# A change to a kernel

A Trainium2 kernel in raw Bass. Each change is traced through the code before it is run; then its result is given, and at the end why.

## The inputs

The reference program's inputs, by name, type and shape:

~~~text
x: float32 [16, 512, 128]
adj: int32 [16, 512, 512]
L0_gnn_W: float32 [128, 128]
L0_gnn_a: float32 [1, 256]
L1_gnn_W: float32 [128, 128]
L1_gnn_a: float32 [256, 1]
L2_gnn_W_w: float32 [128, 128]
L2_gnn_W_b: float32 [128]
L2_gnn_ai_w: float32 [1, 128]
L2_gnn_ai_b: float32 [1]
L2_gnn_aj_w: float32 [1, 128]
L2_gnn_aj_b: float32 [1]
L3_gnn_adj: float32 [1]
L3_gnn_weight: float32 [4, 128, 128]
L3_gnn_bias: float32 [128]
~~~

## The kernel

This version passes the check below. Parts that the changes do not touch are left out, as marked.

~~~python
from contextlib import ExitStack
import concourse.bass as bass
from concourse import mybir
F32 = mybir.dt.float32
BF16 = mybir.dt.bfloat16
I32 = mybir.dt.int32
ALU = mybir.AluOpType
ACT = mybir.ActivationFunctionType
AX = mybir.AxisListType
P = 128
G = 16
N = 512
D = 128
C = N // P
REL = 4
EPS = 1e-5
SLOPE = 0.2
FLOOR = 1e-30
TINY = 1e-37
LAYERS = 3
S1, S2 = 129, 130
FIRST, ALL_STEPS = -4, 2 + G * (LAYERS + 1)
LAST_ATTENTION, ATTENTION_END = G * LAYERS - 4, G * LAYERS + 3
R_EIGHTY, EXPONENT, BIAS, Z, RZ, ABOVE, BELOW, HINGE, WEIGHT = range(9)
LOWEST, BIG = -430.0, 3e38
class Item:
    def __init__(self, l, g, r):
        self.l, self.g, self.r, self.b, self.m = l, g, r % 4, r % 2, g % 8
        self.done = g + (G * l + 1)
        self.of_layer = g + 1
def item(n):
    return Item(n // G, n % G, n % G) if n >= 0 else None
def build(nc, x, adj, adj_rows, w_in, w_out, a_in, b2, ab2, w3, b3, out):
    ctx = ExitStack()
    with ctx:
        def sb(name, shape, dt=F32):
            return ctx.enter_context(nc.sbuf_tensor(name, shape, dt))
        def pb(name, shape, dt=F32):
            return ctx.enter_context(nc.psum_tensor(name, shape, dt))
        sems = {}
        def sem(name):
            if name not in sems:
                sems[name] = ctx.enter_context(nc.semaphore(name))
            return sems[name]
        X = sb("X", [P, G, C, D])
        MT = sb("MT", [P, G, C, N], BF16)
# ... lines 47 to 56 left out
        h_scaled = sb("h_scaled", [P, 2, C, 132])
# ... lines 58 to 64 left out
        PT = sb("PT", [P, 2, C, N])
# ... lines 66 to 77 left out
        rstd = sb("rstd", [P, 2, C])
        neg_mean = sb("neg_mean", [P, 2, C])
        offset = sb("offset", [P, 2, C])
        elu_low_arg = sb("elu_low_arg", [P, C, D])
        split = sb("split", [P, 4, 3, C, D], BF16)
        rest = sb("rest", [P, 2, C, D])
        ident = sb("ident", [P, P])
        ones_bf = sb("ones_bf", [P, 1], BF16)
        col_sum = sb("col_sum", [P, 2, C])
        flag_own = sb("flag_own", [P, 2])
        neg_half = sb("neg_half", [P, C])
        eps_tile = sb("eps_tile", [P, C])
        minus_one = sb("minus_one", [P, C])
        minus_half = sb("minus_half", [P, 1])
        wx = sb("wx", [P, 3, 130])
        w_back = sb("w_back", [P, 3, D])
        a_cols = sb("a_cols", [P, 3, 2])
        w_rel = sb("w_rel", [P, REL, D])
        bias2 = sb("bias2", [P, 130])
        bias2_hi = sb("bias2_hi", [P, 130], BF16)
        bias2_mid = sb("bias2_mid", [P, 130], BF16)
        bias2_rest = sb("bias2_rest", [P, 130])
        bias2_parts = sb("bias2_parts", [P, 130], BF16)
        rank_one = sb("rank_one", [P, 2, P], BF16)
        bias2_col = sb("bias2_col", [P, 1])
        bias3 = sb("bias3", [P, D])
        ab2_sb = sb("ab2_sb", [P, 2])
        shift_k = sb("shift_k", [P, 5])
        b2_a = sb("b2_a", [P, 2])
        floor_col = sb("floor_col", [P, 1])
        minus_full = sb("minus_full", [P, G, C])
        big_col = sb("big_col", [P, G, C])
        flag_int = sb("flag_int", [P, 1], I32)
        xT_ps = pb("xT_ps", [P, N])
        h_ps = pb("h_ps", [P, 2, 512])
        rows_ps = pb("rows_ps", [P, N])
        o_ps = [pb(f"o_ps{b}", [P, C, 256]) for b in range(2)]
        h_all_ps = h_ps[:, :, 0:260].rearrange("p k (c w) -> p k c w", c=2)
        smax_ps, h_mean_ps = h_ps[:, 0, 260:260 + P], h_ps[:, 1, 260:260 + D]
        def h_chunk_ps(c, width):
            return h_ps[:, c // 2, (c % 2) * 130:(c % 2) * 130 + width]
        sums_ps = (xT_ps, rows_ps)
        block = ctx.enter_context(nc.Block())
        def halves_of(chunks):
            return chunks.rearrange("p (k c) w -> p k c w", k=2)
        def pipeline(slot, begin, end, items):
            for n in range(begin, end):
                slot(lambda k, n=n: item(n + k) if n + k < items else None, n)
        def last_layers(attention_slot, relation_slot):
            def slot(at, n):
                if n < ATTENTION_END:
                    attention_slot(lambda k: at(k) if at(k) and at(k).l < LAYERS else None, n)
                relation_slot(lambda k: at(k) if at(k) and at(k).l == LAYERS else None, n)
            return slot
        def halves(it):
            return it.of_layer + (G if it.l == 2 else 0)
        def settle(eng):
            eng.wait_ge(sem("ready"), 1)
        def not_binary(eng):
            eng.wait_ge(sem("flag"), 1)
            return eng.value_load(flag_int[0:1, 0:1], min_val=0, max_val=1) > 0
        @block.sync
        def _(sp):
            def load_x(it):
                sp.dma_start(X[:, it.g, :, :], x[it.g, :, :, :]).then_inc(sem(f"x_in{it.g}"), 16)
            for n in range(G):
                if n >= 2:
                    sp.wait_ge(sem(f"mask_in{n - 2}"), 16)
                load_x(item(n))
            sp.dma_start(w_rel[:, :, :], w3.rearrange("r d o -> d r o")).then_inc(sem("w_late"), 16)
            sp.dma_start(bias3[:, :], b3.partition_broadcast(P)).then_inc(sem("w_late"), 16)
            with sp.If(not_binary(sp)):
                sp.wait_ge(sem("out"), 16 * G)
                with sp.Fori(0, G) as g:
                    settle(sp)
                    sp.wait_ge(sem("re_adj_free"), g + 1)
                    sp.dma_start(adj_in[:, :, :], adj[g, :, :, :]).then_inc(sem("re_in"), 16)
                    sp.dma_start(X[:, g, :, :], x[g, :, :, :]).then_inc(sem("re_in"), 16)
                    sp.wait_ge(sem("re_x"), g * (LAYERS + 1) + (LAYERS + 1))
                    sp.dma_start(out[g, :, :, :], X[:, g, :, :]).then_inc(sem("re_out"), 16)
                sp.wait_ge(sem("re_out"), 16 * G)
        W_IN, B_IN = 16 * 3, 16 * 3
        @block.gpsimd
        def _(pool):
            pool.memset(ident[:], 0.0).then_inc(sem("ident_zero"), 1)
            pool.wait_ge(sem("ident_zero"), 1)
            pool.affine_select(out=ident[:], in_=ident[:], compare_op=ALU.not_equal, fill=1.0, base=0,
                               pattern=[[-1, P]], channel_multiplier=1).then_inc(sem("ident"), 1)
            pool.memset(neg_half[:], -0.5)
            pool.memset(eps_tile[:], EPS)
            pool.memset(minus_one[:], -1.0).then_inc(sem("pool_const"), 1)
            pool.wait_ge(sem("pool_const"), 1)
            def load_mask(it):
                pool.dma_start(MT[:, it.g, :, :], adj[it.g, :, :, :]).then_inc(sem(f"mask_in{it.g}"), 16)
            def mean(it):
                if it.l == 2:
                    if it.g >= 2:
                        pool.wait_ge(sem("y_lin"), it.of_layer - 2)
                elif it.g >= 2:
                    pool.wait_ge(sem("residual"), it.done - 2)
                pool.wait_ge(sem("h_mean"), halves(it))
                if it.l == 0:
                    pool.wait_ge(sem("empty_row"), it.of_layer)
                pool.tensor_tensor(mean_term[:, it.b, :, :],
                                   h_mean[:, it.m, :].unsqueeze(1).broadcast_to([P, C, D]),
                                   empty_row[:, it.g, :].unsqueeze(2).broadcast_to([P, C, D]),
                                   ALU.mult).then_inc(sem("mean_raw"), 1)
            def add_residual(it):
                if it.g >= 2:
                    pool.wait_ge(sem("y_sum"), it.done - 2)
                pool.wait_ge(sem(f"x_in{it.g}"), 16)
                pool.wait_ge(sem("mean_raw"), it.done)
                pool.tensor_tensor(residual[:, it.b, :, :], X[:, it.g, :, :], mean_term[:, it.b, :, :],
                                   ALU.add).then_inc(sem("residual"), 1)
            def scale_h(it):
                if it.l == 1:
                    pool.wait_ge(sem("rz_col"), it.of_layer)
                    by, first = col_tmp[:, it.b, RZ, :], 1
                else:
                    pool.wait_ge(sem("factors"), halves(it))
                    by, first = factors[:, it.b, 2, :], 0
                if it.l > 0 or it.g >= 2:
                    pool.wait_ge(sem("att"), it.done - 2)
                pool.tensor_tensor(h_scaled[:, it.b, :, first:1 + D], hx[:, it.r, :, first:1 + D],
                                   by.unsqueeze(2).broadcast_to([P, C, 1 + D - first]),
                                   ALU.mult).then_inc(sem("h_scaled"), 1)
            def find_rstd(it):
                pool.wait_ge(sem("mean_var"), it.done)
                pool.tensor_tensor(var_eps[:, it.b, :], mean_var[:, it.b, :, 1], eps_tile[:], ALU.add)\
                    .then_inc(sem("var_eps"), 1)
                pool.wait_ge(sem("var_eps"), it.done)
                pool.tensor_tensor(rstd[:, it.b, :], var_eps[:, it.b, :], neg_half[:], ALU.pow)\
                    .then_inc(sem("rstd"), 1)
            def find_offset(it):
                pool.tensor_tensor(neg_mean[:, it.b, :], mean_var[:, it.b, :, 0], minus_one[:], ALU.mult)\
                    .then_inc(sem("neg_mean"), 1)
                pool.wait_ge(sem("rstd"), it.done)
                pool.wait_ge(sem("neg_mean"), it.done)
                pool.tensor_tensor(offset[:, it.b, :], neg_mean[:, it.b, :], rstd[:, it.b, :], ALU.mult)\
                    .then_inc(sem("offset"), 1)
            def elu_low(it):
                pool.wait_ge(sem("elu_exp"), it.done - G)
                pool.tensor_tensor(elu_exp[:, :, :], elu_exp[:, :, :], X[:, it.g, :, :], ALU.add)\
                    .then_inc(sem("elu_low"), 1)
            def attention_slot(at, n):
                if at(8) and at(8).l == 0:
                    load_mask(at(8))
                if at(1) and at(1).l != 1:
                    scale_h(at(1))
                if at(-1) and at(-1).l == 1:
                    elu_low(at(-1))
                if at(-1) and at(-1).l == 0:
                    mean(at(-1))
                    add_residual(at(-1))
                if at(1) and at(1).l == 2:
                    mean(at(1))
                if at(-1) and at(-1).l == 2:
                    elu_low(at(-1))
                if at(-2):
                    find_rstd(at(-2))
                    find_offset(at(-2))
                if at(1) and at(1).l == 1:
                    scale_h(at(1))
            def relation_slot(at, n):
                if at(1):
                    it = at(1)
                    pool.wait_ge(sem("y_sum"), it.done - 2)
                    pool.wait_ge(sem("x_new"), it.done - G)
                    pool.tensor_tensor(residual[:, it.b, :, :], X[:, it.g, :, :],
                                       bias3[:, :].unsqueeze(1).broadcast_to([P, C, D]),
                                       ALU.add).then_inc(sem("residual"), 1)
                if at(-1):
                    find_rstd(at(-1))
                    find_offset(at(-1))
# ... lines 252 to 304 left out
            for g in range(8 + FIRST):
                load_mask(item(g))
            pipeline(attention_slot, FIRST, LAST_ATTENTION, G * LAYERS)
            pool.wait_ge(sem("w_late"), 32)
            pipeline(last_layers(attention_slot, relation_slot), LAST_ATTENTION, ALL_STEPS, G * (LAYERS + 1))
            with pool.If(not_binary(pool)):
                redo()
        @block.tensor
        def _(pe):
            pe.wait_ge(sem("w_in"), W_IN)
            for l in range(LAYERS):
                last = pe.matmul(xT_ps[:, 2 * l:2 * l + 2], w_back[:, l, :], a_cols[:, l, :], start=True, stop=True)
            last.then_inc(sem("wa_ps"), 1)
            pe.wait_ge(sem("ident"), 1)
            pe.wait_ge(sem("wa"), 1)
            pe.wait_ge(sem("ones"), 1)
            def transpose_x(rows):
                for c in range(C):
                    last = pe.transpose(xT_ps[:, c * P:(c + 1) * P], rows[:, c, :], ident[:])
                return last
            def next_transpose(it):
                if it.l > 0 or it.g >= 1:
                    pe.wait_ge(sem("xT"), it.done - 1)
                if it.l == 0:
                    pe.wait_ge(sem(f"x_in{it.g}"), 16)
                else:
                    pe.wait_ge(sem("x_new"), it.done - G)
                transpose_x(X[:, it.g, :, :]).then_inc(sem("xT_ps"), 1)
            def project_layer(l, b):
                for c in range(C):
                    last = pe.matmul(h_chunk_ps(c, 130), xT[:, b, c * P:(c + 1) * P], wx[:, l, :],
                                     start=True, stop=(l != 2))
                    if l == 2:
                        last = pe.matmul(h_chunk_ps(c, 130), rank_one[0:65, 0, :], bias2_parts[0:65, :],
                                         start=False, stop=True)
                if l in (0, 2):
                    last = pe.matmul(h_mean_ps, x_sum[:, b:b + 1].broadcast_to([P, P]), wx[:, l, 0:D],
                                     start=True, stop=(l != 2))
                    if l == 2:
                        last = pe.matmul(h_mean_ps, rank_one[0:65, 1, :], bias2_parts[0:65, 0:D],
                                         start=False, stop=True)
                return last
            def project(it):
                pe.wait_ge(sem("xT"), it.done)
                if it.l > 0 or it.g >= 1:
                    pe.wait_ge(sem("hx"), it.done - 1)
                    pe.wait_ge(sem("smax"), it.done - 1)
                if it.l == 2 and it.g == 0:
                    pe.wait_ge(sem("bias2_parts"), 1)
                last = project_layer(it.l, it.b)
                last.then_inc(sem("h_ps"), 1)
            def spread_max(it):
                pe.wait_ge(sem("smax_own"), it.done)
                pe.transpose(smax_ps, smax_own[:, it.b:it.b + 1].broadcast_to([P, P]), ident[:])\
                    .then_inc(sem("smax_ps"), 1)
            def spread_rows(it):
                if it.l == 1:
                    pe.wait_ge(sem("below"), it.of_layer)
                else:
                    pe.wait_ge(sem("factors"), halves(it))
                last = item(it.done - 2)
                if last and last.l == 1:
                    pe.wait_ge(sem("edge_lin"), last.of_layer * C)
                elif last:
                    pe.wait_ge(sem("PT"), last.done * C)
                for c in range(C):
                    col = col_tmp[:, it.b, BELOW, c:c + 1] if it.l == 1 else factors[:, it.b, 0, c:c + 1]
                    last = pe.transpose(rows_ps[:, c * P:(c + 1) * P], col.broadcast_to([P, P]), ident[:])
                last.then_inc(sem("rows_ps"), 1)
            def attend(it):
                pe.wait_ge(sem("PT"), it.done * C)
                pe.wait_ge(sem("h_scaled"), it.done)
                if it.done > 2 and item(it.done - 3).l == 0:
                    pe.wait_ge(sem("y_sum"), it.done - 2)
                first = 1 if it.l == 1 else 0
                for ic in range(C):
                    for jc in range(C):
                        last = pe.matmul(o_ps[it.b][:, ic, first:1 + D], PT[:, it.b, jc, ic * P:(ic + 1) * P],
                                         h_scaled[:, it.b, jc, first:1 + D], start=(jc == 0), stop=(jc == C - 1))
                last.then_inc(sem("att"), 1)
            def attention_slot(at, n):
                if at(1):
                    spread_rows(at(1))
                if at(2):
                    spread_max(at(2))
                if n == G + 2:
                    pe.wait_ge(sem("flag_own"), 1)
                    pe.wait_ge(sem("xT"), at(3).done)
                    pe.transpose(xT_ps[:, 0:P], flag_own[:, 0:1].broadcast_to([P, P]), ident[:])\
                        .then_inc(sem("flag_ps"), 1)
                    pe.wait_ge(sem("flag_max"), 1)
                if at(4):
                    next_transpose(at(4))
                if at(3):
                    project(at(3))
                if n == -1:
                    pe.wait_ge(sem("b_in"), B_IN)
                    pe.matmul(o_ps[1][:, 0, 0:2], bias2_col[:, 0:1].broadcast_to([P, P]), a_cols[:, 2, :],
                              start=True, stop=True).then_inc(sem("b2_ps"), 1)
                if at(0):
                    attend(at(0))
            def gather(it):
                pe.wait_ge(sem("split"), it.of_layer)
                if it.g == 0:
                    pe.wait_ge(sem("xT"), G * LAYERS)
                elif it.g == 1:
                    pe.wait_ge(sem("PT"), G * LAYERS * C)
                else:
                    pe.wait_ge(sem("sum_taken"), it.of_layer - 2)
                for jc in range(C):
                    for part in range(3):
                        last = pe.matmul(sums_ps[it.b][:], split[:, it.r, part, jc, :], MT[:, it.g, jc, :],
                                         start=(jc == 0 and part == 0), stop=(jc == C - 1 and part == 2))
                last.then_inc(sem("sums"), 1)
            def project_sum(it):
                pe.wait_ge(sem("sum_taken"), it.of_layer)
                if it.g < 2:
                    pe.wait_ge(sem("y_lin"), G - 1 + it.g)
                else:
                    pe.wait_ge(sem("y_sum"), it.done - 2)
                for c in range(C):
                    last = pe.matmul(o_ps[it.b][:, c, 1:1 + D], xT[:, it.b, c * P:(c + 1) * P], w_rel[:, 0, :],
                                     start=True, stop=True)
                last.then_inc(sem("att"), 1)
            def relation_slot(at, n):
                if at(1):
                    gather(at(1))
                if at(0):
                    project_sum(at(0))
            def redo():
                with pe.Fori(0, G) as g:
                    for l in range(LAYERS):
                        k = g * LAYERS + (l + 1)
                        pe.wait_ge(sem("re_x_cur"), g * (LAYERS + 1) + (l + 1))
                        transpose_x(x_cur).then_inc(sem("re_xT_ps"), 1)
                        pe.wait_ge(sem("re_xT"), g * (LAYERS + 1) + (l + 1))
                        last = project_layer(l, 0)
                        last.then_inc(sem("re_h_ps"), 1)
                        pe.wait_ge(sem("re_own"), k)
# ... lines 444 to 483 left out
        def _(act):
# ... lines 485 to 494 left out
            act.wait_ge(sem("ones"), 1)
            def take_xT(it):
                act.wait_ge(sem("xT_ps"), it.done)
                if it.l > 0 or it.g >= 2:
                    act.wait_ge(sem("h_ps"), it.done - 2)
                extra = dict(accum_out=x_sum[:, it.b:it.b + 1]) if it.l in (0, 2) else {}
                act.activation(xT[:, it.b, :], xT_ps[:], ACT.Copy, **extra).then_inc(sem("xT"), 1)
            def take_h(it):
                act.wait_ge(sem("h_ps"), it.done)
                if it.l in (0, 2):
                    if it.l > 0 or it.g >= 8:
                        act.wait_ge(sem("mean_raw"), halves(it) - 8)
                    act.activation(h_mean[:, it.m, :], h_mean_ps, ACT.Copy,
                                   scale=1.0 / N).then_inc(sem("h_mean"), 1)
                act.copy(halves_of(hx[:, it.r, :, 1:131]), h_all_ps).then_inc(sem("hx"), 1)
            def node_factors(it):
                act.wait_ge(sem("smax"), it.done)
                act.activation(shifts[:, it.b, :], shift_k[:, 0:3], ACT.Copy, scale=smax[:, it.b:it.b + 1])\
                    .then_inc(sem("shifts"), 1)
                act.wait_ge(sem("shifts"), halves(it))
                if it.l > 0 or it.g >= 2:
                    act.wait_ge(sem("PT"), (it.done - 2) * C)
                    act.wait_ge(sem("h_scaled"), it.done - 2)
                raw = factors_raw[:, it.b, :, :]
                act.activation(raw[:, 0, :], hx[:, it.r, :, S1], ACT.Relu, scale=1 - SLOPE,
                               bias=shifts[:, it.b, 0:1])
                act.activation(raw[:, 1, :], hx[:, it.r, :, S2], ACT.Exp, scale=1 - SLOPE,
                               bias=shifts[:, it.b, 1:2])
                act.activation(raw[:, 2, :], hx[:, it.r, :, S2], ACT.Exp, scale=SLOPE,
                               bias=shifts[:, it.b, 2:3]).then_inc(sem("factors_raw"), 1)
                act.wait_ge(sem("factors_raw"), halves(it))
                act.activation(factors[:, it.b, 0, :], raw[:, 0, :], ACT.Exp, scale=-1.0)
                act.activation(factors[:, it.b, 1:3, :], raw[:, 1:3, :], ACT.Identity, bias=floor_col[:, 0:1])\
                    .then_inc(sem("factors"), 1)
            def column_hinge(it):
                act.wait_ge(sem("above"), it.of_layer)
                act.activation(col_tmp[:, it.b, HINGE, :], col_tmp[:, it.b, ABOVE, :], ACT.Exp, scale=SLOPE - 1)\
                    .then_inc(sem("hinge"), 1)
            def take_rows(it):
                act.wait_ge(sem("rows_ps"), it.done)
                if it.g >= 1:
                    act.wait_ge(sem("edge_lin"), (it.of_layer - 1) * C)
                act.activation(q_rows[:, :], rows_ps[:], ACT.Exp, scale=SLOPE)
                act.activation(rows_ps[:], rows_ps[:], ACT.Exp).then_inc(sem("rows_taken"), 1)
            def elu(it):
                if it.l > 1 or it.g >= 1:
                    act.wait_ge(sem("elu_exp"), it.done - (G + 1))
                if it.l == 1:
                    act.wait_ge(sem("att"), it.done)
                    lin_ps = o_ps[it.b][:, :, 1:1 + D]
                    act.activation(elu_low_arg[:, :, :], lin_ps, ACT.Relu, scale=-1.0)\
                        .then_inc(sem("elu_low_arg"), 1)
                else:
                    act.wait_ge(sem("y_lin"), it.of_layer)
                    act.activation(elu_low_arg[:, :, :], lin[:, it.b, :, :], ACT.Relu, scale=-1.0)\
                        .then_inc(sem("elu_low_arg"), 1)
                if it.done > G + 1:
                    act.wait_ge(sem("y_sum"), it.done - 1)
                act.wait_ge(sem("elu_low_arg"), it.done - G)
                act.activation(elu_exp[:, :, :], elu_low_arg[:, :, :], ACT.Exp, scale=-1.0)\
                    .then_inc(sem("elu_exp"), 1)
            def normalize(b, g, offset_sem, done, name):
                act.wait_ge(offset_sem, done)
                for c in range(C):
                    last = act.activation(X[:, g, c, :], y[:, b, c, :], ACT.Identity, bias=offset[:, b, c:c + 1],
                                          scale=rstd[:, b, c:c + 1])
                last.then_inc(sem(name), 1)
            def take_norm(it):
                normalize(it.b, it.g, sem("offset"), it.done, "x_new")
            def flag(it):
                act.wait_ge(sem(f"mask_in{it.g}"), 16)
                if it.g >= 1:
                    act.wait_ge(sem("flag_sum"), it.of_layer - 1)
                act.activation(square_out[:, :], MT[:, it.g, :, :].rearrange("p c i -> p (c i)"), ACT.Square,
                               bias=minus_half[:, 0:1], accum_out=flag_sum[:, it.g, :])\
                    .then_inc(sem("flag_sum"), 1)
            def attention_slot(at, n):
                if at(1) and at(1).l == 1:
                    take_rows(at(1))
                if at(-1) and at(-1).l == 1:
                    elu(at(-1))
                if at(2) and at(2).l in (0, 2):
                    node_factors(at(2))
                if at(2) and at(2).l == 1:
                    column_hinge(at(2))
                if at(-1) and at(-1).l == 2:
                    elu(at(-1))
                if at(-3) and at(-3).l != 1:
                    take_norm(at(-3))
                if at(-2) and at(-2).l == 1:
                    take_norm(at(-2))
                if at(3):
                    take_h(at(3))
                if at(4):
                    take_xT(at(4))
                if n == -1:
                    act.wait_ge(sem("b2_ps"), 1)
                    act.copy(b2_a[:, :], o_ps[1][:, 0, 0:2]).then_inc(sem("b2_a"), 1)
                if at(0) and at(0).l == 0:
                    flag(at(0))
            def relation_slot(at, n):
                if at(3):
                    it = at(3)
                    act.wait_ge(sem("split_rest"), it.of_layer)
                    act.copy(split[:, it.r, 1, :, :], rest[:, it.b, :, :]).then_inc(sem("split_mid"), 1)
                if at(4):
                    it = at(4)
                    act.wait_ge(sem("x_new"), it.done - G)
                    if it.g >= 4:
                        act.wait_ge(sem("sums"), it.of_layer - 4)
                    act.copy(split[:, it.r, 0, :, :], X[:, it.g, :, :]).then_inc(sem("split_hi"), 1)
                if at(1):
                    it = at(1)
                    act.wait_ge(sem("sums"), it.of_layer)
                    if it.g >= 2:
                        act.wait_ge(sem("att"), it.done - 2)
                    act.copy(xT[:, it.b, :], sums_ps[it.b][:]).then_inc(sem("sum_taken"), 1)
                if at(-2):
                    it = at(-2)
                    take_norm(it)
                    act.wait_ge(sem("x_new"), it.done)
                    act.dma_start(out[it.g, :, :, :], X[:, it.g, :, :]).then_inc(sem("out"), 16)
            def redo():
                with act.Fori(0, G) as g:
                    for l in range(LAYERS):
                        k = g * LAYERS + (l + 1)
                        act.wait_ge(sem("re_xT_ps"), g * (LAYERS + 1) + (l + 1))
                        act.activation(xT[:, 0, :], xT_ps[:], ACT.Copy, accum_out=x_sum[:, 0:1])\
                            .then_inc(sem("re_xT"), 1)
                        act.wait_ge(sem("re_h_ps"), k)
                        if l != 1:
                            act.activation(h_mean[:, 0, :], h_mean_ps, ACT.Copy,
                                           scale=1.0 / N).then_inc(sem("re_h_mean"), 1)
                        act.copy(halves_of(hx[:, 0, :, 1:131]), h_all_ps).then_inc(sem("re_hx"), 1)
                        act.wait_ge(sem("re_smax"), k)
                        k0 = 3 if l == 1 else 0
                        act.activation(shifts[:, 0, 0:3 if l != 1 else 2], shift_k[:, k0:5 if l == 1 else 3], ACT.Copy,
                                       scale=smax[:, 0:1]).then_inc(sem("re_shifts"), 1)
                        act.wait_ge(sem("re_shifts"), k)
                        if l == 1:
                            act.activation(col_tmp[:, 0, EXPONENT, :], hx[:, 0, :, S2], ACT.Relu, scale=1 - SLOPE,
                                           bias=shifts[:, 0, 0:1]).then_inc(sem("re_terms"), 1)
                            act.wait_ge(sem("re_rows"), k)
                            act.activation(q_rows[:, :], rows_ps[:], ACT.Copy, scale=SLOPE)\
                                .then_inc(sem("re_rows_taken"), 1)
                            for c in range(C):
                                act.wait_ge(sem("re_edge_lin"), g * C + (c + 1))
                                act.activation(edge[:, c, :], edge[:, c, :], ACT.Exp, bias=col_tmp[:, 0, BIAS, c:c + 1],
                                               scale=col_full[:, 0, c:c + 1]).then_inc(sem("re_edge"), 1)
                        else:
                            raw = factors_raw[:, 0, :, :]
                            act.activation(raw[:, 0, :], hx[:, 0, :, S1], ACT.Relu, scale=1 - SLOPE,
                                           bias=shifts[:, 0, 0:1])
                            act.activation(raw[:, 1, :], hx[:, 0, :, S2], ACT.Exp, scale=1 - SLOPE,
                                           bias=shifts[:, 0, 1:2])
                            act.activation(raw[:, 2, :], hx[:, 0, :, S2], ACT.Exp, scale=SLOPE,
                                           bias=shifts[:, 0, 2:3]).then_inc(sem("re_raw"), 1)
                            act.wait_ge(sem("re_raw"), g * 2 + (1 if l == 0 else 2))
                            act.activation(factors[:, 0, 0, :], raw[:, 0, :], ACT.Exp, scale=-1.0)
                            act.activation(factors[:, 0, 1:3, :], raw[:, 1:3, :], ACT.Identity, bias=floor_col[:, 0:1])\
                                .then_inc(sem("re_terms"), 1)
# ... lines 656 to 677 left out
            def redo_norm(g, k):
                settle(act)
                act.wait_ge(sem("re_offset"), k)
                for c in range(C):
                    last = act.activation(X[:, g, c, :], y[:, 0, c, :], ACT.Identity, bias=offset[:, 0, c:c + 1],
                                          scale=rstd[:, 0, c:c + 1])
                last.then_inc(sem("re_x"), 1)
# ... lines 685 to 690 left out
        def _(dve):
# ... lines 692 to 700 left out
            def split_bias2():
                dve.wait_ge(sem("b2_a"), 1)
                dve.tensor_tensor(bias2[:, D:D + 2], b2_a[:, :], ab2_sb[:, :], ALU.add).then_inc(sem("bias2"), 1)
                dve.wait_ge(sem("bias2"), 1)
                dve.tensor_copy(bias2_hi[:, :], bias2[:, :]).then_inc(sem("bias2"), 1)
                dve.wait_ge(sem("bias2"), 2)
                dve.tensor_copy(bias2_parts[0:1, :], bias2_hi[0:1, :])
                dve.tensor_tensor(bias2_rest[:, :], bias2[:, :], bias2_hi[:, :], ALU.subtract)\
                    .then_inc(sem("bias2"), 1)
                dve.wait_ge(sem("bias2"), 3)
                dve.tensor_copy(bias2_mid[:, :], bias2_rest[:, :]).then_inc(sem("bias2"), 1)
                dve.wait_ge(sem("bias2"), 4)
                dve.tensor_copy(bias2_parts[32:33, :], bias2_mid[32:33, :])
                dve.tensor_tensor(bias2_parts[64:65, :], bias2_rest[64:65, :], bias2_mid[64:65, :], ALU.subtract)\
                    .then_inc(sem("bias2_parts"), 1)
            def own_max(it):
                dve.wait_ge(sem("hx"), it.done)
                s = S1 if it.l == 1 else S2
                dve.tensor_reduce(smax_own[:, it.b:it.b + 1], hx[:, it.r, :, s], AX.X, ALU.max)\
                    .then_inc(sem("smax_own"), 1)
            def take_max(it):
                dve.wait_ge(sem("smax_ps"), it.done)
                dve.tensor_reduce(smax[:, it.b:it.b + 1], smax_ps, AX.X, ALU.max).then_inc(sem("smax"), 1)
            def node_terms(it):
                dve.wait_ge(sem("smax"), it.done)
                if it.g >= 2:
                    dve.wait_ge(sem("rows_ps"), it.done - 2)
                dve.tensor_scalar(col_tmp[:, it.b, BELOW, :], hx[:, it.r, :, S1], smax[:, it.b:it.b + 1], LOWEST,
                                  ALU.subtract, ALU.max).then_inc(sem("below"), 1)
                dve.tensor_scalar(col_tmp[:, it.b, ABOVE, :], hx[:, it.r, :, S2], smax[:, it.b:it.b + 1], 0.0,
                                  ALU.add, ALU.max).then_inc(sem("above"), 1)
            def column_weight(it):
                dve.wait_ge(sem("hinge"), it.of_layer)
                dve.wait_ge(sem("big_col"), it.of_layer)
                dve.tensor_tensor(col_tmp[:, it.b, WEIGHT, :], col_tmp[:, it.b, HINGE, :], big_col[:, it.g, :],
                                  ALU.max).then_inc(sem("col_weight"), 1)
            def edges(it):
                dve.wait_ge(sem("rows_taken"), it.of_layer)
                dve.wait_ge(sem("col_weight"), it.of_layer)
                for c in range(C):
                    dve.scalar_tensor_tensor(out=edge[:, c, :], in0=q_rows[:, :],
                                             scalar=col_tmp[:, it.b, WEIGHT, c:c + 1], in1=rows_ps[:],
                                             op0=ALU.mult, op1=ALU.max).then_inc(sem("edge_lin"), 1)
            def weights(it, cs):
                if cs[0] == 0:
                    if it.l > 0 or it.g >= 2:
                        dve.wait_ge(sem("att"), it.done - 2)
                    if it.l != 1:
                        dve.wait_ge(sem("rows_ps"), it.done)
                    if it.l == 0:
                        dve.wait_ge(sem(f"mask_in{it.g}"), 16)
                for c in cs:
                    m = MT[:, it.g, c, :]
                    if it.l == 1:
                        dve.wait_ge(sem("edge_lin"), it.g * C + (c + 1))
                        dve.scalar_tensor_tensor(out=PT[:, it.b, c, :], in0=m, scalar=empty_col[:, it.g, c:c + 1],
                                                 in1=edge[:, c, :], op0=ALU.max, op1=ALU.min,
                                                 accum_out=col_tmp[:, it.b, Z, c:c + 1]).then_inc(sem("PT"), 1)
                    else:
                        extra = dict(accum_out=col_sum[:, it.b, c:c + 1]) if it.l == 0 else {}
                        dve.scalar_tensor_tensor(out=PT[:, it.b, c, :], in0=rows_ps[:],
                                                 scalar=factors[:, it.b, 1, c:c + 1], in1=m, op0=ALU.max,
                                                 op1=ALU.mult, **extra).then_inc(sem("PT"), 1)
            def find_empty_columns(it):
                dve.wait_ge(sem("PT"), it.done * C)
                dve.tensor_scalar(empty_col[:, it.g, :], col_sum[:, it.b, :], 0.0, None, ALU.is_equal)\
                    .then_inc(sem("empty_col"), 1)
                dve.tensor_scalar(big_col[:, it.g, :], col_sum[:, it.b, :], 0.0, BIG, ALU.is_equal, ALU.mult)\
                    .then_inc(sem("big_col"), 1)
            def column_sums(it):
                dve.wait_ge(sem("PT"), it.done * C)
                z = col_tmp[:, it.b, Z, :]
                dve.tensor_scalar(z, z, TINY, None, ALU.max).then_inc(sem("z_col"), 1)
            def column_factors(it):
                dve.wait_ge(sem("z_col"), it.of_layer)
                dve.reciprocal(col_tmp[:, it.b, RZ, :], col_tmp[:, it.b, Z, :]).then_inc(sem("rz_col"), 1)
            def row_sums(it):
                dve.wait_ge(sem("att"), it.done)
                if it.l == 0:
                    dve.tensor_scalar(empty_row[:, it.g, :], o_ps[it.b][:, :, 0], 0.0, None, ALU.is_equal)\
                        .then_inc(sem("empty_row"), 1)
                dve.tensor_scalar(z_row[:, it.b, :], o_ps[it.b][:, :, 0], TINY, None, ALU.max)\
                    .then_inc(sem("z_row"), 1)
            def row_factors(it):
                dve.wait_ge(sem("z_row"), halves(it))
                dve.reciprocal(rz_row[:, it.b, :], z_row[:, it.b, :]).then_inc(sem("rz_row"), 1)
            def take_out(it):
                o = o_ps[it.b]
                if it.l not in (0, 2):
                    dve.wait_ge(sem("att"), it.done)
                if it.l == 2:
                    dve.wait_ge(sem("y_sum"), it.done - 2)
                elif it.l > 0 or it.g >= 2:
                    dve.wait_ge(sem("x_new"), it.done - 2)
                if it.l in (0, 2):
                    dve.wait_ge(sem("rz_row"), halves(it))
                    if it.l == 0:
                        dve.wait_ge(sem("residual"), it.done)
                    else:
                        dve.wait_ge(sem("mean_raw"), halves(it))
                    add, to = (residual, y) if it.l == 0 else (mean_term, lin)
                    for c in range(C):
                        last = dve.scalar_tensor_tensor(out=to[:, it.b, c, :], in0=o[:, c, 1:1 + D],
                                                        scalar=rz_row[:, it.b, c:c + 1], in1=add[:, it.b, c, :],
                                                        op0=ALU.mult, op1=ALU.add)
                    last.then_inc(sem("y_sum" if it.l == 0 else "y_lin"), 1)
                else:
                    dve.wait_ge(sem("residual"), it.of_layer + G)
                    dve.tensor_tensor(y[:, it.b, :, :], o[:, :, 1:1 + D], residual[:, it.b, :, :],
                                      ALU.add).then_inc(sem("y_sum"), 1)
            def add_elu(it):
                dve.wait_ge(sem("elu_low"), it.done - G)
                dve.wait_ge(sem("x_new"), it.done - 2)
                high = o_ps[it.b][:, :, 1:1 + D] if it.l == 1 else lin[:, it.b, :, :]
                dve.scalar_tensor_tensor(out=y[:, it.b, :, :], in0=high, scalar=0.0,
                                         in1=elu_exp[:, :, :], op0=ALU.max, op1=ALU.add).then_inc(sem("y_sum"), 1)
            def moments(b, y_sem, stats_sem, done):
                dve.wait_ge(y_sem, done)
                for c in range(C):
                    last = dve.bn_stats(stats[:, c, :], y[:, b, c, :])
                last.then_inc(stats_sem, 1)
            def mean_and_variance(b, stats_sem, done, name):
                settle(dve)
                dve.wait_ge(stats_sem, done)
                for c in range(C):
                    last = dve.bn_aggr(mean_var[:, b, c, :], stats[:, c, :])
                last.then_inc(sem(name), 1)
            def finish(it):
                if it.l > 0 or it.g >= 1:
                    dve.wait_ge(sem("mean_var"), it.done - 1)
                moments(it.b, sem("y_sum"), sem("stats"), it.done)
            def aggregate(it):
                mean_and_variance(it.b, sem("stats"), it.done, "mean_var")
            def attention_slot(at, n):
                if n == 0:
                    split_bias2()
                if at(-1) and at(-1).l in (0, 2):
                    row_sums(at(-1))
                if at(2):
                    take_max(at(2))
                if at(-1) and at(-1).l in (0, 2):
                    row_factors(at(-1))
                if at(1) and at(1).l == 1:
                    edges(at(1))
                if at(2) and at(2).l == 1:
                    node_terms(at(2))
                if at(-2) and at(-2).l == 0:
                    take_out(at(-2))
                if at(-1) and at(-1).l == 2:
                    take_out(at(-1))
                if at(-2) and at(-2).l == 2:
                    add_elu(at(-2))
                if at(-2) and at(-2).l != 1:
                    finish(at(-2))
                if at(1):
                    weights(at(1), (0, 1))
                if at(-2) and at(-2).l != 1:
                    aggregate(at(-2))
                if at(-1) and at(-1).l == 1:
                    add_elu(at(-1))
                if at(-1) and at(-1).l == 1:
                    finish(at(-1))
                if at(1):
                    weights(at(1), (2, 3))
                if at(3):
                    own_max(at(3))
                if at(1) and at(1).l == 1:
                    column_sums(at(1))
                if at(-1) and at(-1).l == 1:
                    aggregate(at(-1))
                if at(1) and at(1).l == 0:
                    find_empty_columns(at(1))
                if at(2) and at(2).l == 1:
                    column_weight(at(2))
                if at(1) and at(1).l == 1:
                    column_factors(at(1))
                if n == G + 1:
                    dve.wait_ge(sem("flag_sum"), G)
                    dve.tensor_reduce(flag_own[:, 0:1], flag_sum[:, :, 0], AX.X, ALU.max).then_inc(sem("flag_own"), 1)
                    dve.wait_ge(sem("flag_ps"), 1)
                    dve.tensor_reduce(flag_own[:, 1:2], xT_ps[:, 0:P], AX.X, ALU.max).then_inc(sem("flag_max"), 1)
                    dve.wait_ge(sem("flag_max"), 1)
                    dve.tensor_scalar(flag_int[:, :], flag_own[:, 1:2], 0.25 * C * N, None, ALU.is_gt)\
                        .then_inc(sem("flag"), 1)
            def relation_slot(at, n):
                if at(-1):
                    take_out(at(-1))
                    finish(at(-1))
                if at(3):
                    it = at(3)
                    dve.wait_ge(sem("split_mid"), it.of_layer)
                    dve.tensor_tensor(split[:, it.r, 2, :, :], rest[:, it.b, :, :], split[:, it.r, 1, :, :],
                                      ALU.subtract).then_inc(sem("split"), 1)
                if at(4):
                    it = at(4)
                    dve.wait_ge(sem("split_hi"), it.of_layer)
                    if it.g >= 2:
                        dve.wait_ge(sem("split"), it.of_layer - 2)
                    dve.tensor_tensor(rest[:, it.b, :, :], X[:, it.g, :, :], split[:, it.r, 0, :, :], ALU.subtract)\
                        .then_inc(sem("split_rest"), 1)
                if at(-1):
                    aggregate(at(-1))
            def redo():
                dve.sem_inc(sem("re_adj_free"), 1)
                with dve.Fori(0, G) as g:
                    dve.wait_ge(sem("re_in"), g * 32 + 32)
                    for l in range(LAYERS):
                        k = g * LAYERS + (l + 1)
                        k_outer = g * 2 + (1 if l == 0 else 2)
                        if l == 0:
                            dve.tensor_scalar(MT[:, g, :, :], adj_in[:, :, :], 0, None, ALU.not_equal)\
                                .then_inc(sem("re_mask"), 1)
                            dve.wait_ge(sem("re_mask"), g * 2 + 1)
                        if l == 1:
                            positive = square_out[:, :].rearrange("p (c i) -> p c i", c=C)
                            dve.tensor_scalar(positive, adj_in[:, :, :], 0, None, ALU.is_gt)\
                                .then_inc(sem("re_mask"), 1)
                            dve.wait_ge(sem("re_mask"), g * 2 + 2)
                            dve.tensor_scalar(MT[:, g, :, :], positive, 1.0, None, ALU.mult).then_inc(sem("re_positive"), 1)
                            dve.tensor_reduce(col_sum[:, 0, :], positive, AX.X, ALU.add)\
                                .then_inc(sem("re_col_sum"), 1)
                            dve.wait_ge(sem("re_positive"), g + 1)
                            dve.wait_ge(sem("re_col_sum"), g + 1)
                            dve.tensor_scalar(empty_col[:, 0, :], col_sum[:, 0, :], 0.0, None, ALU.is_equal)\
                                .then_inc(sem("re_empty_col"), 1)
                            dve.wait_ge(sem("re_empty_col"), g + 1)
                            dve.tensor_scalar(minus_full[:, 0, :], empty_col[:, 0, :], -1.0, None, ALU.add)
                            dve.tensor_scalar(col_full[:, 0, :], empty_col[:, 0, :], -1.0, 1.0, ALU.mult, ALU.add)\
                                .then_inc(sem("re_col_full"), 1)
                            dve.wait_ge(sem("re_col_full"), g + 1)
                        dve.wait_ge(sem("re_hx"), k)
                        if l == 1:
                            dve.tensor_scalar(col_tmp[:, 0, R_EIGHTY, :], hx[:, 0, :, S2], 1 - SLOPE, None,
                                              ALU.mult).then_inc(sem("re_r_eighty"), 1)
                        dve.tensor_reduce(smax_own[:, 0:1], hx[:, 0, :, S1 if l == 1 else S2], AX.X, ALU.max)\
                            .then_inc(sem("re_own"), 1)
                        dve.wait_ge(sem("re_max_ps"), k)
                        dve.tensor_reduce(smax[:, 0:1], smax_ps, AX.X, ALU.max).then_inc(sem("re_smax"), 1)
                        if l == 1:
                            redo_columns(g, k)
                        else:
                            dve.wait_ge(sem("re_rows"), k)
                            for c in range(C):
# ... lines 944 to 1013 left out
            def redo_moments(k):
                moments(0, sem("re_y"), sem("re_stats"), k)
                mean_and_variance(0, sem("re_stats"), k, "re_mean_var")
# ... lines 1017 to 1020 left out
def kernel(x, adj, L0_gnn_W, L0_gnn_a, L1_gnn_W, L1_gnn_a, L2_gnn_W_w, L2_gnn_W_b, L2_gnn_ai_w, L2_gnn_ai_b,
# ... lines 1022 to 1041 left out
    args = [nc.dram_tensor(name, a.shape, mybir.dt.from_np(a.dtype), kind="ExternalInput").ap()
            for name, a in arrays.items()]
    out = nc.dram_tensor("out", (G, P, C, D), F32, kind="ExternalOutput").ap()
# ... lines 1045 to 1048 left out
~~~

## The check

Each version is built for the chip and then run in the instruction-level simulator with its race detector on. The run must end, and the outputs must be finite and agree with the reference within bounds. A version can fail by a data race, a semaphore race, a deadlock, NaN or inf, wrong values, a read of memory that it has not written, or a refusal by the build. The simulator fills memory that was never written with NaN and refuses most reads of bytes that still belong to an earlier tile.

## Change 1, to the kernel above

~~~diff
--- before.py
+++ after.py
@@ -141,8 +141,8 @@
             def load_x(it):
                 sp.dma_start(X[:, it.g, :, :], x[it.g, :, :, :]).then_inc(sem(f"x_in{it.g}"), 16)
             for n in range(G):
-                if n >= 2:
-                    sp.wait_ge(sem(f"mask_in{n - 2}"), 16)
+                if n >= 4:
+                    sp.wait_ge(sem(f"mask_in{n - 3}"), 16)
                 load_x(item(n))
             sp.dma_start(w_rel[:, :, :], w3.rearrange("r d o -> d r o")).then_inc(sem("w_late"), 16)
             sp.dma_start(bias3[:, :], b3.partition_broadcast(P)).then_inc(sem("w_late"), 16)
@@ -374,7 +374,7 @@
             def attend(it):
                 pe.wait_ge(sem("PT"), it.done * C)
                 pe.wait_ge(sem("h_scaled"), it.done)
-                if it.done > 2 and item(it.done - 3).l == 0:
+                if it.done > 2 and item(it.done - 3).l < 2:
                     pe.wait_ge(sem("y_sum"), it.done - 2)
                 first = 1 if it.l == 1 else 0
                 for ic in range(C):
@@ -568,6 +568,11 @@
                 act.activation(square_out[:, :], MT[:, it.g, :, :].rearrange("p c i -> p (c i)"), ACT.Square,
                                bias=minus_half[:, 0:1], accum_out=flag_sum[:, it.g, :])\
                     .then_inc(sem("flag_sum"), 1)
+            def take_next(at):
+                if at(3):
+                    take_h(at(3))
+                if at(4):
+                    take_xT(at(4))
             def attention_slot(at, n):
                 if at(1) and at(1).l == 1:
                     take_rows(at(1))
@@ -575,18 +580,19 @@
                     elu(at(-1))
                 if at(2) and at(2).l in (0, 2):
                     node_factors(at(2))
-                if at(2) and at(2).l == 1:
-                    column_hinge(at(2))
                 if at(-1) and at(-1).l == 2:
                     elu(at(-1))
+                in_column_layer = at(1) and at(1).l == 1
+                if in_column_layer:
+                    take_next(at)
                 if at(-3) and at(-3).l != 1:
                     take_norm(at(-3))
                 if at(-2) and at(-2).l == 1:
                     take_norm(at(-2))
-                if at(3):
-                    take_h(at(3))
-                if at(4):
-                    take_xT(at(4))
+                if not in_column_layer:
+                    take_next(at)
+                if at(2) and at(2).l == 1:
+                    column_hinge(at(2))
                 if n == -1:
                     act.wait_ge(sem("b2_ps"), 1)
                     act.copy(b2_a[:, :], o_ps[1][:, 0, 0:2]).then_inc(sem("b2_a"), 1)
@@ -832,11 +838,11 @@
             def aggregate(it):
                 mean_and_variance(it.b, sem("stats"), it.done, "mean_var")
             def attention_slot(at, n):
-                if n == 0:
+                if n == 8:
                     split_bias2()
                 if at(-1) and at(-1).l in (0, 2):
                     row_sums(at(-1))
-                if at(2):
+                if at(2) and not (at(2).l == 1 and at(0).l == 1):
                     take_max(at(2))
                 if at(-1) and at(-1).l in (0, 2):
                     row_factors(at(-1))
@@ -844,6 +850,8 @@
                     edges(at(1))
                 if at(2) and at(2).l == 1:
                     node_terms(at(2))
+                if at(3) and at(1) and at(1).l == 1:
+                    own_max(at(3))
                 if at(-2) and at(-2).l == 0:
                     take_out(at(-2))
                 if at(-1) and at(-1).l == 2:
@@ -856,24 +864,24 @@
                     weights(at(1), (0, 1))
                 if at(-2) and at(-2).l != 1:
                     aggregate(at(-2))
-                if at(-1) and at(-1).l == 1:
-                    add_elu(at(-1))
-                if at(-1) and at(-1).l == 1:
-                    finish(at(-1))
                 if at(1):
                     weights(at(1), (2, 3))
-                if at(3):
+                if at(3) and not (at(1) and at(1).l == 1):
                     own_max(at(3))
                 if at(1) and at(1).l == 1:
                     column_sums(at(1))
-                if at(-1) and at(-1).l == 1:
-                    aggregate(at(-1))
                 if at(1) and at(1).l == 0:
                     find_empty_columns(at(1))
                 if at(2) and at(2).l == 1:
                     column_weight(at(2))
                 if at(1) and at(1).l == 1:
                     column_factors(at(1))
+                if at(3) and at(3).l == 1 and at(1).l == 1:
+                    take_max(at(3))
+                if at(-1) and at(-1).l == 1:
+                    add_elu(at(-1))
+                    finish(at(-1))
+                    aggregate(at(-1))
                 if n == G + 1:
                     dve.wait_ge(sem("flag_sum"), G)
                     dve.tensor_reduce(flag_own[:, 0:1], flag_sum[:, :, 0], AX.X, ALU.max).then_inc(sem("flag_own"), 1)
~~~

### Trace

1. The diff, in order.
 - `load_x` loop: the throttle becomes `n >= 4` on `mask_in{n - 3}`. Touches `X` and the `x_in` semaphores.
 - `attend`: its `y_sum` wait now covers `item(it.done - 3).l < 2`. Touches `o_ps`.
 - ACT: `take_next` holds `take_h`/`take_xT`. When `at(1).l == 1` it runs before `take_norm`, otherwise after. `column_hinge` goes after both.
 - DVE: `split_bias2` moves from slot 0 to slot 8.
 - DVE: in the column layer `take_max` moves from the start of slot n+1 (`at(2)`) to late in slot n (`at(3)`). Touches `smax`, `smax_ps`.
 - DVE: `own_max` moves ahead of the weights when `at(1).l == 1`. Touches `smax_own`, `hx`.
 - DVE: for l == 1, `add_elu`, `finish` and `aggregate` move behind `weights (2,3)` and the column work. Touches `y`, `stats`, `mean_var`, `o_ps`.

2. X loads. x4 waits for mask 1, x15 for mask 12; x2 and x3 wait for nothing. Each load writes its own `X[:, g]` and its own semaphore. Pool issues masks 0 to 3 up front and mask g in slot g-8; x_in g is first needed by the transpose in slot g-4. The gate asks for an older mask than before, so it is looser. Closed.

3. Is every `take_max` run exactly once? Slot n runs item n+3 late if items n+3 and n+1 are both layer 1; slot n+1 skips the same item under the same test.
 - Item 17: slot 15, early, since `at(0)` is 15 (layer 0).
 - Item 18: end of slot 15; skipped in slot 16.
 - Item 31: end of slot 28; skipped in slot 29.
 - Item 32: slot 30, early.
 The order is ascending and each `smax` count is met once. The `own_max` conditions are complements. For negative items, `at(1)` is None and the `and` short-circuits.

4. Can the late `take_max(n+3)` deadlock? It needs `spread_max(n+3)`, in PE slot n+1, behind `spread_rows(n+2)`. That needs `below` of n+2 and `edge_lin` of n+1, both from earlier in DVE slot n. PE must first finish slot n:
 - `project(n+3)` needs `smax` of n+2, from the end of DVE slot n-1.
 - `attend(n)` needs PT(n) from slot n-1, `h_scaled(n)` from Pool slot n-1, and `y_sum >= n-1`.
 With n = 20, item 18's `add_elu` ran in DVE slot 19. With n = 17, item 15's `take_out` is in slot 17, ahead of the late `take_max(20)`. No edge points forward.

5. Can the early `own_max(n+3)` deadlock? It needs `take_h(n+3)` in ACT slot n, after `take_rows(n+1)` and `elu(n-1)`. `edges(n+1)`, ahead of it on DVE, needs that same `take_rows`. `elu(n-1)` needs `att` of n-1 (PE slot n-1) and `y_sum >= n-1` (item n-2, DVE slot n-1). `project(n+3)` stands before `attend(n)` in PE slot n, so slots 15 to 17, where `take_out` follows `own_max`, hold no cycle. In slot 30 `node_factors(32)` also precedes `take_h`; it needs `smax` of 32 (start of DVE slot 30), PT of item 30 (slot 29) and `h_scaled` of item 30. Closed.

6. The flag exchange. DVE slot 17 runs `take_max(20)`, `add_elu(16)` and `aggregate(16)`, then waits for `flag_ps`. PE slot 18 does `spread_rows(19)` and `spread_max(20)` before it waits for `flag_own`, so `take_max(20)` is served first. PE also needs `xT` of item 21, which ACT takes in slot 17. ACT slot 18 waits for `xT_ps` of 22 before its `take_norm` calls, but DVE slot 17 needs only `x_new >= 15`, item 14, normalized in ACT slot 17. The loop opens.

7. Does the earlier `take_h` overwrite live `hx`? `take_h(n+3)` reuses the slot of n-1. Its wait on `h_ps` of n+3 follows PE's `attend(n-1)`, which waited for `h_scaled` of n-1 and PT of n-1. At n = 16, with no `elu(15)`, the same PE chain covers item 15. `take_xT` keeps its `h_ps` wait. `smax(n+3)` replaces item n+1, whose reader `node_terms(n+1)` ran in DVE slot n-1. `smax_own(n+3)` follows `take_max(n+1)`, which waited for the transpose. Bank 0 of `h_ps`: `project` waits for both `hx` and `smax`. Closed.

8. `o_ps` reuse after `add_elu` moves. Formerly `add_elu(n-2)` preceded the second half of `weights(n)` in slot n-1, so `PT` carried the order. Now `weights(n)` can finish first. The widened wait gives item 20 `y_sum >= 19`, item 18's `add_elu`. Items 32 and 33 wait for 31 and 32, since items 30 and 31 have l == 1. ACT's reader `elu` precedes `add_elu` through `elu_low`. The wait replaces the lost order exactly.

9. `y`, `stats`, `mean_var`. In slot 17, `finish(15)` and `aggregate(15)` come first; `finish(16)` waits for `mean_var >= 16`. `y_sum` order stays 15, then 16. `add_elu(n-1)` waits `x_new >= n-2`, so Pool's reads of `mean_var` for n-3 are over before `aggregate(n-1)` writes. `take_norm(n-2)` in ACT slot n needs `mean_var` from DVE slot n-1, so `column_hinge(n+2)`, now behind it, still reaches `column_weight(n+2)` in DVE slot n. At n = 16 ACT normalizes item 13, with its moments from slot 15. `HINGE` reuse is ordered by `above`, produced after the older `column_weight`.

10. `split_bias2` in slot 8. Its first wait, on `b2_a` in slot 0, also ordered ACT's copy from `o_ps[1]` before `PT` of item 1, hence before `attend(1)`. Does anything else? `factors` of item 1 is incremented before the copy in ACT slot -1, so `h_scaled(1)` does not help. But PE slot 1 begins with `spread_rows(2)`, which waits `factors >= 3`. That increment comes from `node_factors(2)` in ACT slot 0, after the copy on ACT, whose queue the Trainium skill calls strict FIFO. So `attend(1)` follows the read. `bias2_parts` is first needed in PE slot 29, long after DVE slot 8. Closed by a line other than the original.

11. Slots 31 to 33 leave the column layer. Slot 31: `own_max(34)` needs ACT's `take_norm(29)`, whose `mean_var` came from DVE slot 30. `add_elu(30)` is at the end of slot 31, and only PE slot 32 and ACT slot 32 need it. Slot 32 ends with `add_elu(31)`, before `take_out(32)` in slot 33. No cycle, and the order of `y_sum` holds.

12. Redo code is partly left out; the changed hunks do not enter it. The riskiest new access is `attend` writing `o_ps` while the later `add_elu` may still read, closed by `item(it.done - 3).l < 2`; next is the `b2_a` copy, closed by the `factors` wait of `spread_rows(2)`. No fault stands, so the forecast is a pass.

Verdict before the run: it passes the check (chance of passing: 88 in 100).

### Result

The version passed the check. It also gave the right result on a Trainium2 chip.

## Why change 1 passed

A near version failed with a data race:

~~~text
PsumBankConflict: PSUM bank conflict (core 0): PE WRITE(o_ps1) and the earlier DVE READ(o_ps1) both use PSUM bank 6, partitions 0-31, and nothing orders them: the earlier instruction is DVE instruction #467 and engine PE is only synchronized with DVE instructions through #466.
[cut]
~~~

From that version to this one:

~~~diff
--- before.py
+++ after.py
@@ -375,5 +375,5 @@
                 pe.wait_ge(sem("PT"), it.done * C)
                 pe.wait_ge(sem("h_scaled"), it.done)
-                if it.done > 2 and item(it.done - 3).l == 0:
+                if it.done > 2 and item(it.done - 3).l < 2:
                     pe.wait_ge(sem("y_sum"), it.done - 2)
                 first = 1 if it.l == 1 else 0
~~~

The place most easily broken is `o_ps` reuse. The change moves `add_elu(at(-1))` behind `weights(at(1), (2, 3))`. In the passing kernel it stood ahead, so `pe.wait_ge(sem("PT"), it.done * C)` in `attend` also covered the DVE read of `o_ps[it.b]` two items back. After the move, `PT` no longer covers it. The widened condition `item(it.done - 3).l < 2` restores the order: item 19 has `done` 20, waits for `y_sum >= 18`, and item 17's `add_elu` supplies that count.

The near version differs only in that line, and its message reports a PE write of `o_ps1` against a DVE read, with PE synchronized through #466 and the read at #467. The pair is likely `attend` of item 19 and `add_elu` of item 17, with #466 the late `take_max` of item 21, which `project` of item 22 awaits through `smax >= 22`. Item 18, on `o_ps[0]`, would be covered anyway: PE slot 18 waits for `flag_max`, which DVE increments after `add_elu` of item 16. The rule, from the Trainium skill's PSUM page and the message, is that two engines may not touch one bank in one quadrant unordered.

The trace in hindsight. Step 8 decided it: it found that `PT` had carried the order and that the widened `y_sum` wait takes over. The near run confirms that the wait is needed. Step 11 is false in "only PE slot 32 and ACT slot 32 need it": DVE's `take_out` of item 32, in slot 33, waits for `y_sum` at 33 - 2 = 31, which is item 30's `add_elu`, and `finish` of item 30 waits for 31 too. The finding of no cycle stands. Step 4 is false at n = 15 in "from the end of DVE slot n-1": `smax` of item 17 comes from the early `take_max` at the start of DVE slot 15, as step 3 says; that is still ahead of the late `take_max` of item 18, so its finding stands too. The result settles the deadlock doubts of steps 4 to 6 and the `o_ps[1]` doubt of step 10 for the simulator. The reported chip run gave the right result. The redo lines left out were set aside in step 12.

To carry over. When a read of a PSUM buffer moves behind the instruction whose semaphore the next writer awaits, recount for each item whether another wait of that writer still covers the read.
